# A change to a kernel

A Trainium2 kernel in Tile for eight cores. Each change is traced through the code before it is run; then its result is given, and at the end why.

## The inputs

From the reference program:

~~~python
kernel_name = 'mk_macaron_d1_jaxref_r8_a2d548'
~~~

The reference program's inputs, by name, type and shape, before any split over the cores:

~~~text
L0_attn_x: bfloat16 [16, 256, 128]
L0_attn_ln_w: bfloat16 [128]
L0_attn_ln_b: bfloat16 [128]
L0_attn_wq: bfloat16 [16, 128, 8]
L0_attn_wk: bfloat16 [16, 128, 8]
L0_attn_wv: bfloat16 [16, 128, 8]
L0_attn_wo: bfloat16 [128, 128]
L0_ffn_ln1_weight: bfloat16 [128]
L0_ffn_ln1_bias: bfloat16 [128]
L0_ffn_ln2_weight: bfloat16 [128]
L0_ffn_ln2_bias: bfloat16 [128]
L0_ffn_qkv_weight: bfloat16 [256, 128]
L0_ffn_proj_weight: bfloat16 [128, 128]
L0_ffn_router_weight: bfloat16 [128, 8]
L0_ffn_moe_w1: bfloat16 [8, 128, 512]
L0_ffn_moe_w2: bfloat16 [8, 512, 128]
~~~

## The kernel

This version passes the check below. Lines that stand in the diff are not repeated here, as marked.

~~~python
import numpy as np
import ml_dtypes
from contextlib import ExitStack
from concourse import bass, mybir
BF = mybir.dt.bfloat16
F32 = mybir.dt.float32
I32 = mybir.dt.int32
ALU = mybir.AluOpType
ACTF = mybir.ActivationFunctionType
AX = mybir.AxisListType
ET = mybir.EngineType
GROUPS = [list(range(8))]
EPS = 1e-5
NEG = -1.0e9
ISQ8 = 1.0 / (8.0 ** 0.5)
CAP = 1280.0
LO, HI = 1.0e-15, 1.0e15
LNEXP = "natural_log_exp_and_others"
def input_shard_spec():
    return {"L0_attn_x": (None, ("core_a", "core_b", "hbm"), None)}
class K:
    pass
def bc(ap, axis, n):
    u = ap.unsqueeze(axis)
    shape = list(u.shape)
    shape[axis] = n
    return u.broadcast_to(shape)
def const_table():
    p = np.arange(128)
    f = np.arange(128)
    cols = {}
    cols["ident"] = (f[None] == p[:, None])
    cols["kmask"] = ((f[None] >> 4) == ((p[:, None] >> 3) & 7))
    cols["vmask"] = ((f[None, :64] >> 3) == (p[:, None] >> 4))
    cols["cneg"] = np.where(f[None, :16] < (p[:, None] & 15), NEG, 0.0)
    cols["rmask"] = (f[None, :4] == (p[:, None] >> 5))
    i, r4, b8 = p >> 5, (p >> 3) & 3, p & 7
    t = 32 * r4 + 4 * b8 + i
    cols["tri"] = (t[:, None] <= t[None, :])
    cols["lt"] = ((f[None] >> 3) == (p[:, None] >> 3)) & (f[None] > p[:, None])
    cols["ssum"] = (f[None, :16] == (p[:, None] >> 3))
    cols["ga"] = ((f[None] >> 3) > (p[:, None] & 15))
    cols["gb"] = ((f[None] >> 3) == (p[:, None] & 15))
    cols["ones"] = np.ones((128, 1))
    cols["cm"] = (f[None, :8] > (p[:, None] >> 4))
    off, o = {}, 0
    for n, a in cols.items():
        off[n] = (o, o + a.shape[1])
        o += a.shape[1]
    return np.concatenate([np.asarray(a, np.float32) for a in cols.values()], 1).astype(ml_dtypes.bfloat16), off
def setup(k):
    nc, cp, ins = k.nc, k.const, k.ins
    tab, off = const_table()
    dram = nc.inline_tensor(tab, name="ctab")
    xt = k.work.tile([128, 4, 128], BF, name="xt")
    qk = cp.tile([128, 2, 128], BF, name="qkraw")
    ct = cp.tile([128, tab.shape[1]], BF, name="ctab_sb")
    lnb = cp.tile([128, 6], BF, name="lnb")
    pw = cp.tile([128, 128], BF, name="pwraw")
    k.wr = cp.tile([128, 8], BF, name="wr")
    k.w1 = cp.tile([128, 8, 512], BF, name="w1")
    k.w2 = cp.tile([128, 8, 4, 128], BF, name="w2")
    names = ["L0_ffn_ln1_weight", "L0_ffn_ln1_bias", "L0_ffn_ln2_weight", "L0_ffn_ln2_bias", "L0_attn_ln_w", "L0_attn_ln_b"]
    def lnload(q, j):
        q.dma_start(out=lnb[:, j : j + 1], in_=ins[names[j]].rearrange("(p o) -> p o", o=1))
    def wload(e):
        nc.sync.dma_start(out=k.w1[:, e : e + 2, :], in_=ins["L0_ffn_moe_w1"][e : e + 2].rearrange("e h f -> h e f"))
        nc.sync.dma_start(out=k.w2[:, e : e + 2, :, :], in_=ins["L0_ffn_moe_w2"][e : e + 2].rearrange("e (t p) h -> p e t h", p=128))
    nc.sync.dma_start(out=xt[:].rearrange("p a b -> p (a b)"), in_=ins["L0_attn_x"].rearrange("s (b i) h -> (s b) (i h)", i=4))
    nc.scalar.dma_start(out=ct[:], in_=dram[:, :])
    for n, (a, b) in off.items():
        setattr(k, n, ct[:, a:b])
    nc.sync.dma_start(out=qk[:], in_=ins["L0_ffn_qkv_weight"].rearrange("(a p) h -> p a h", p=128))
    lnload(nc.sync, 0)
    lnload(nc.sync, 1)
    nc.sync.dma_start(out=pw[:], in_=ins["L0_ffn_proj_weight"][:, :])
    wload(0)
    lnload(nc.sync, 2)
    lnload(nc.sync, 3)
    nc.sync.dma_start(out=k.wr[:], in_=ins["L0_ffn_router_weight"][:, :])
    for e in (2, 4, 6):
        wload(e)
    k.awo = cp.tile([128, 128], BF, name="awo")
    nc.sync.dma_start(out=k.awo[:], in_=ins["L0_attn_wo"][:, :])
    lnload(nc.sync, 4)
    lnload(nc.sync, 5)
    k.aw = []
    for n in ["L0_attn_wq", "L0_attn_wk", "L0_attn_wv"]:
        t = cp.tile([128, 16, 8], BF, name=n + "_s")
        nc.sync.dma_start(out=t[:], in_=ins[n].rearrange("h p e -> p h e"))
        k.aw.append(t[:].rearrange("p h e -> p (h e)"))
    k.wqm = cp.tile([128, 4, 128], BF, name="wqm")
    nc.gpsimd.memset(k.wqm[:], 0.0)
    for hh in range(4):
        o = k.wqm[:, hh, :].rearrange("p (g x e) -> p g x e", x=4, e=8)[:, :, hh, :]
        nc.gpsimd.tensor_copy(o, k.aw[0].rearrange("p (g x e) -> p g x e", x=4, e=8)[:, :, hh, :])
    k.wsrc = cp.tile([128, 512], BF, name="wsrc")
# ... lines 98 to 106 stand in the diff
    k.wqkv = cp.tile([128, 4, 64], BF, name="wqkv")
    def early():
        for a in range(2):
            pt = k.bank(6 + a, [128, 128], BF, "wt")
            nc.tensor.transpose(pt[:], qk[:, a, :], k.ident)
            nc.vector.tensor_copy(
                k.wqkv[:, :, 32 * a : 32 * a + 32].rearrange("p x (v d) -> p v x d", v=4),
                pt[:].rearrange("p (v x d) -> p v x d", v=4, x=4),
            )
    def late():
        nc.gpsimd.tensor_copy(k.lnv[:, 2:6], lnb[:, 2:6])
# ... lines 118 to 124 stand in the diff
        nc.scalar.copy(k.wp[:], pt[:])
        cmf = cp.tile([128, 1], F32, name="cmf")
        nc.gpsimd.tensor_copy(cmf[:], k.cm[:, bass.ds(k.pid, 1)])
        k.cmf = cmf
    def late2():
        k.gmat = cp.tile([128, 128], BF, name="gmat")
        nc.vector.scalar_tensor_tensor(k.gmat[:], k.gb, k.cmf[:], k.ga, ALU.mult, ALU.add)
    k.early, k.late, k.late2 = early, late, late2
    return xt
def warm(k, bank, n, cols=512, src=None):
    if k.safe:
        return
    t = k.bank(bank, [128, 512], F32, "warm")
    for _ in range(n):
        k.nc.tensor.matmul(t[:, 0:cols], k.wsrc[:, 0:128], (k.wsrc if src is None else src)[:, 0:cols], start=True, stop=True)
def affine_evac(k, dst, src, col, on_act):
    w, b = k.lnv[:, col : col + 1], k.lnv[:, col + 1 : col + 2]
    if on_act:
# ... lines 143 to 176 stand in the diff
    nm = wk.tile([128, 2, 2, 128], BF, name="nm", tag="nm")
    for p in range(2):
        sS = k.bank(4 + p, [128, 2, 128], F32, "sS")
        nc.tensor.matmul(sS[:], k.cmS, bc(k.ident, 1, 2), start=True, stop=False)
        for b in range(8):
            nc.tensor.matmul(
                sS[32 * (b % 4) : 32 * (b % 4) + 32, b // 4, :],
                qt[64 * p : 64 * p + 64, b].rearrange("h j s -> h (j s)"),
                kx[64 * p : 64 * p + 64, b].rearrange("h a t -> h (a t)"),
                start=False, stop=(b >= 4), tile_position=(64 * p, 32 * (b % 4)),
            )
        mx = k.small.tile([128, 2, 8], F32, name="mx", tag="mx")
        nc.vector.tensor_reduce(mx[:], sS[:].rearrange("h g (a t) -> h g a t", a=8), AX.X, ALU.max)
        for g in range(2):
            nc.vector.tensor_scalar(nm[:, p, g, :].rearrange("h (a t) -> h a t", a=8), bc(mx[:, g, :], 2, 16), -1.0, None, ALU.mult)
    return nm
def check(k, rl, col):
# ... lines 194 to 210 stand in the diff
        for p in range(2):
            T.transpose(pt[:, p, :], n[:, 2 * q + p, :], k.ident)
# ... lines 213 to 220 stand in the diff
        for x in range(2):
            for p in range(2):
                T.matmul(kvX[64 * p : 64 * p + 64, x, :], k.wqkv[:, 2 + x, :], lts[q][:, p].rearrange("h b s -> h (b s)"), start=True, stop=True)
        for x in range(2):
# ... lines 225 to 254 stand in the diff
                    kx[64 * p : 64 * p + 64, b].rearrange("h a t -> h (a t)"),
                    qts[q][64 * p : 64 * p + 64, b].rearrange("h j s -> h (j s)"),
                    start=False, stop=(b == 7 and not k.safe),
                )
            if k.safe:
                for g in range(2):
                    T.matmul(sT[:, 4 * g : 4 * g + 4, :], nm[:, p, g, :], k.ident, start=False, stop=(g == 1))
            A.activation(pT[:, p], sT[:], ACTF.Exp)
        pTs.append(pT)
    for q in range(2):
        vxt = wk.tile([128, 8, 8, 16], BF, name="vxt", tag="vxt%d" % q)
        V.tensor_tensor(vxt[:], bc(kvs[q][:, 1], 2, 8), km, ALU.mult)
        vxts.append(vxt)
    psls, psos, rls, ots = [], [], [], []
    vxs = []
    psvs = []
    for q in range(2):
        psv = k.bank(2 + q, [128, 8, 128], BF, "psv")
        for b in range(8):
            T.transpose(psv[:, b, :], vxts[q][:, b].rearrange("h a t -> h (a t)"), k.ident)
        psl = k.bank(5 if q == 0 else 7, [128, 8, 32], F32, "psl")
        for p in range(2):
            T.matmul(psl[64 * p : 64 * p + 64], k.vmask, pTs[q][:, p], start=True, stop=True)
        rl = wk.tile([128, 8, 32], F32, name="rl", tag="rl%d" % q)
        A.activation(rl[:], psl[:], ACTF.Ln)
        A.activation(rl[:], rl[:], ACTF.Exp, scale=-1.0)
        vx = wk.tile([128, 8, 128], BF, name="vx", tag="vx%d" % q)
        V.tensor_copy(vx[:], psv[:])
        rls.append(rl)
        vxs.append(vx)
    psps = [None] * 4
    def hres(i):
        psps[i] = k.bank(i, [128, 128], F32, "psp")
        T.matmul(psps[i][:], k.ident, h[:, i, :], start=True, stop=False)
    hres(0)
    hres(1)
    for q in range(2):
        pso = k.bank(4 if q == 0 else 6, [128, 8, 32], F32, "pso")
        for p in range(2):
            for b in range(8):
                T.matmul(pso[64 * p : 64 * p + 64, b, :], vxs[q][:, b, 64 * p : 64 * p + 64], pTs[q][:, p, b, :], start=True, stop=True)
        ot = wk.tile([128, 32, 8], BF, name="ot", tag="ot%d" % q)
        V.tensor_tensor(ot[:].rearrange("h m b -> h b m"), pso[:], rls[q][:], ALU.mult)
        ots.append(ot)
    hres(2)
    hres(3)
    for q in range(2):
        for p in range(2):
            i = 2 * q + p
            for j in range(2):
                T.matmul(
                    psps[i][:],
                    ots[q][64 * p : 64 * p + 64, 16 * j : 16 * j + 16, :].rearrange("h s b -> h (s b)"),
                    k.wp[64 * p : 64 * p + 64, j, :],
                    start=False, stop=(j == 1),
                )
    src2 = [t[:] for t in psps]
    mv2 = k.small.tile([128, 4, 2], F32, name="mv2", tag="mv")
    n2 = wk.tile([128, 4, 128], BF, name="n2", tag="n")
    xTs, p1s, acts = [], {}, {}
    lg = k.small.tile([128, 4, 8], F32, name="lg", tag="lg")
    acc = wk.tile([128, 4, 128], F32, name="acc", tag="acc")
    pr = []
    def h1(it):
        half, e = it // 8, it % 8
        p1s[it] = k.bank(6 if it % 2 == 0 else 4, [128, 4, 256], F32, "p1")
        for ft in range(4):
            T.matmul(p1s[it][:, ft, :], k.w1[:, e, 128 * ft : 128 * ft + 128], xTs[half], start=True, stop=True)
    def gelu(it):
        acts[it] = k.actp.tile([128, 4, 256], BF, name="act", tag="act")
        A.activation(acts[it][:], p1s[it][:], ACTF.Gelu)
    def residual(q):
# ... lines 327 to 333 stand in the diff
        affine_evac(k, xT[:], pt2[:], 2, False)
        xTs.append(xT[:].rearrange("h a b -> h (a b)"))
        if q == 0:
            residual(0)
# ... lines 338 to 355 stand in the diff
        V.max(m8[:, i, :], lg[:, i, :])
    sel = k.small.tile([128, 4, 8], BF, name="sel", tag="sel")
    V.tensor_tensor(sel[:], lg[:], m8[:, :, 1:2].broadcast_to([128, 4, 8]), ALU.is_ge)
    df = k.small.tile([128, 4], F32, name="df", tag="df")
    V.tensor_tensor(df[:], m8[:, :, 0], m8[:, :, 1], ALU.subtract)
    residual(1)
    if late2 is not None:
        late2()
    pc = k.bank(0, [128, 8], F32, "pc")
    for i in range(4):
        T.matmul(pc[0:16, :], k.ssum, sel[:, i, :], start=(i == 0), stop=(i == 3))
    cnt = wk.tile([16, 8], BF, name="cnt", tag="cnt")
    V.tensor_copy(cnt[:], pc[0:16, :])
# ... lines 369 to 375 stand in the diff
    wa = k.small.tile([128, 4, 8], F32, name="wa", tag="wa")
    V.tensor_tensor(wa[:], lg[:], m8[:, :, 0:1].broadcast_to([128, 4, 8]), ALU.is_ge)
    V.tensor_tensor(wa[:], wa[:], bc(th[:], 2, 8), ALU.mult)
    wb = k.small.tile([128, 4, 8], F32, name="wb", tag="wb")
    V.tensor_tensor(wb[:], sel[:], bc(w2h[:], 2, 8), ALU.mult)
    V.tensor_tensor(wa[:], wa[:], wb[:], ALU.add)
    pre = k.small.tile([128, 5, 8], BF, name="pre", tag="pre")
    V.memset(pre[:, 0, :], 0.0)
    for i in range(4):
        V.tensor_tensor(pre[:, i + 1, :], pre[:, i, :], sel[:, i, :], ALU.add)
    cw = k.small.tile([128, 4, 8], F32, name="cw", tag="cw")
    def weights():
        prk = k.bank(0, [128, 4, 8], F32, "prk")
        T.matmul(prk[:], k.lt, bc(pre[:, 4, :], 1, 4), start=True, stop=False)
        T.matmul(prk[:], k.ident, pre[:, 0:4, :], start=False, stop=False)
        T.matmul(prk[:], k.gmat[:], bc(cnta[:], 1, 4), start=False, stop=True)
        V.scalar_tensor_tensor(cw[:].rearrange("p a b -> p (a b)"), prk[:].rearrange("p a b -> p (a b)"), CAP, wa[:].rearrange("p a b -> p (a b)"), ALU.is_lt, ALU.mult)
    pys, outs = {}, [wk.tile([128, 2, 128], BF, name="xo", tag="xo%s%d" % (tag, q)) for q in range(2)]
    def ymm(it):
        e = it % 8
        if it < 14:
            if it % 2 == 0:
                pys[it] = k.bank(1 + (it // 2) % 3, [128, 4, 128], F32, "py")
            py = [pys[it - it % 2][:, 2 * (it % 2) + p, :] for p in range(2)]
        elif it == 14:
            py = [t[:, p, :] for t in [k.bank(2, [128, 2, 128], F32, "py")] for p in range(2)]
        else:
            py = [k.bank(b, [128, 128], F32, "py")[:] for b in (3, 0)]
        for p in range(2):
            for ft in range(4):
                T.matmul(py[p], acts[it][:, ft, 128 * p : 128 * p + 128], k.w2[:, e, ft, :], start=(ft == 0), stop=(ft == 3))
        return py
    def combine(it, py):
        half, e = it // 8, it % 8
        for p in range(2):
            i = 2 * half + p
# ... lines 412 to 426 stand in the diff
                combine(*x)
            held = []
# ... lines 429 to 434 stand in the diff
                V.tensor_scalar(bad[:], k.ok[:], 0.5, None, ALU.is_lt)
            if it == 12:
                ps = k.bank(0, [16, 12], F32, "ps")
                T.matmul(ps[:], k.ssum, bad[:], start=True, stop=True)
                bsum = wk.tile([16, 12], BF, name="bsum", tag="bsum")
                V.tensor_copy(bsum[:], ps[:])
                bada = wk.tile([128, 12], BF, name="bada", tag="bada")
                allgather(k, bada[:], bsum[:], "R p f -> S (R p) f")
            if it == 14:
                pf = k.bank(0, [1, 12], F32, "pf")
                T.matmul(pf[:], k.ones, bada[:], start=True, stop=True)
                fl = wk.tile([1, 13], F32, name="fl", tag="fl")
                V.tensor_scalar(fl[:, 0:12], pf[:], 0.5, 0.0, ALU.is_gt, ALU.max, accum_out=fl[:, 12:13])
# ... lines 448 to 520 stand in the diff
        for s in range(2):
            for r in range(4):
                ro = slice(32 * r, 32 * r + 32)
                for t in range(2):
                    nk = 128 * (t + 1)
                    pM = k.bank(5 if (r + t) % 2 == 0 else 0, [128, 4, 256], F32, "pM")
                    for hh in range(4):
                        T.matmul(pM[:, hh, 0:nk], qxs[s][ro, hh, 128 * t : 128 * t + 128], kTs[s][ro, 0:nk], start=(hh % 2 == 0), stop=False, tile_position=(32 * r, 0))
                        T.matmul(pM[:, hh, nk - 128 : nk], k.trm[:], k.ident, start=False, stop=(hh % 2 == 1))
                    V.tensor_reduce(mxa[:, 2 * s + t, 4 * r : 4 * r + 4], pM[:, :, 0:nk], AX.X, ALU.max)
        nma = wk.tile([128, 4, 16], BF, name="nma", tag="nma")
        V.tensor_scalar(nma[:], mxa[:], -1.0, None, ALU.mult)
    def shift(u, pS):
        s, r = u // 4, u % 4
        for hh in range(4):
            T.matmul(pS[:, 256 * hh : 256 * hh + 128], k.ident, k.trm[:], start=False, stop=False)
            for t in range(2):
                neg = nma[:, 2 * s + t, 4 * r + hh : 4 * r + hh + 1].broadcast_to([128, 128])
                T.matmul(pS[:, 256 * hh + 128 * t : 256 * hh + 128 * t + 128], neg, k.ident, start=False, stop=(t == 1 and hh % 2 == 1))
        for hh in range(4):
            neg = nma[:, 2 * s + 1, 4 * r + hh : 4 * r + hh + 1].broadcast_to([128, 128])
            T.matmul(pS[:, 1024 + 128 * hh : 1152 + 128 * hh], k.ident, k.trm[:], start=False, stop=False)
            T.matmul(pS[:, 1024 + 128 * hh : 1152 + 128 * hh], neg, k.ident, start=False, stop=(hh == 3))
    def scores(u):
# ... lines 545 to 551 stand in the diff
        for h2 in range(2):
            T.matmul(pS[:, 512 * h2 : 512 * h2 + 512].rearrange("p (h c) -> p h c", h=2), lhs[:, 0:128], rhs[:, 2 * h2 : 2 * h2 + 2, :], start=True, stop=not k.safe, **tp)
        T.matmul(pS[:, 1024:1536].rearrange("p (h c) -> p h c", h=4), lhs[:, 128:256], rhs[:, :, 128:256], start=True, stop=not k.safe, **tp)
# ... lines 555 to 566 stand in the diff
        eA, eB = es[u]
        V.tensor_tensor(eA[:, :, 0:128], eA[:, :, 0:128], tri, ALU.mult)
        V.tensor_tensor(eB, eB, tri, ALU.mult)
# ... lines 570 to 627 stand in the diff
    tiles = lambda ts: [t[:, p, :] for t in ts for p in range(2)]
# ... lines 629 to 637 stand in the diff
        allgather(k, every[:], f2(t[:]), "R (s b) f -> S (s R) b f", sizes={"b": 8})
        if q == 0:
            nc.sync.dma_start(out=ov[q], in_=every[:])
# ... lines 641 to 648 stand in the diff
    k = K()
    k.nc, k.tc, k.ins = nc, tc, ins
    out = outs[0]
    with ExitStack() as es:
        k.const = es.enter_context(tc.sbuf_pool(name="const", bufs=1))
        k.work = es.enter_context(tc.sbuf_pool(name="work", bufs=1))
        k.small = es.enter_context(tc.sbuf_pool(name="small", bufs=2))
        k.actp = es.enter_context(tc.sbuf_pool(name="actp", bufs=7))
        k.expp = es.enter_context(tc.sbuf_pool(name="expp", bufs=4))
        k.psum = es.enter_context(tc.psum_pool(name="psum", bufs=1))
        k.nb = 0
        def bank(b, shape, dt, name):
            k.nb += 1
            return k.psum.tile(shape, dt, name="%s_%d" % (name, k.nb), offset=2048 * b)
        k.bank = bank
        k.pid = nc.gpsimd.partition_id()
        k.safe = False
        with tc.manual_schedule(engines={ET.PE, ET.Activation, ET.DVE}):
            xt = setup(k)
            layers(k, xt, out, (k.early, k.late, k.late2))
        rerun = nc.values_load(k.flag[0:1, 0:1], min_val=0, max_val=1)
        with tc.If(rerun > 0):
            k.safe = True
            k.cmS = k.const.tile([128, 8, 16], BF, name="cmS")
            nc.vector.tensor_copy(k.cmS[:], bc(k.cneg, 1, 8))
            k.cmS = k.cmS[:].rearrange("p a s -> p (a s)")
            k.trm = k.const.tile([128, 128], BF, name="trm")
            nc.vector.tensor_scalar(k.trm[:], k.tri, -NEG, NEG, ALU.mult, ALU.add)
            layers(k, xt, out, (None, None, None))
~~~

## The check

Each version is built for the chip and then run in the instruction-level simulator with its race detector on. The run must end, and the outputs must be finite and agree with the reference within bounds. A version can fail by a data race, a semaphore race, a deadlock, NaN or inf, wrong values, a read of memory that it has not written, or a refusal by the build. The simulator fills memory that was never written with NaN and refuses most reads of bytes that still belong to an earlier tile. Tile gives a tile its slot at its first write; tiles of one tag take their slots in the order in which the code first writes them, while other ready work may be reordered; a deadlock over slots is found when the kernel is built.

## Change 1, to the kernel above

~~~diff
--- before.py
+++ after.py
@@ -98,9 +98,10 @@
     nc.vector.memset(k.wsrc[:], 0.0)
     warm(k, 4, 8)
     k.ok = cp.tile([128, 12], F32, name="ok")
-    k.eps = cp.tile([128, 2], F32, name="epsc")
+    k.eps = cp.tile([128, 6], F32, name="epsc")
     nc.vector.memset(k.eps[:, 0:1], EPS)
     nc.vector.memset(k.eps[:, 1:2], EPS * EPS)
+    nc.vector.memset(k.eps[:, 2:6], -0.5)
     nc.scalar.preload_act_table_set(LNEXP)
     k.lnv = cp.tile([128, 6], F32, name="lnv")
     nc.gpsimd.tensor_copy(k.lnv[:, 0:2], lnb[:, 0:2])
@@ -118,7 +119,7 @@
         k.wp = cp.tile([128, 2, 128], BF, name="wp")
         pwp = cp.tile([128, 2, 64], BF, name="pwperm")
         nc.gpsimd.tensor_copy(pwp[:].rearrange("p j (v d) -> p j v d", v=8), pw[:].rearrange("p (v j d) -> p j v d", v=8, j=2))
-        pt = k.bank(6, [128, 2, 128], BF, "wt")
+        pt = k.bank(2, [128, 2, 128], BF, "wt")
         for j in range(2):
             for p in range(2):
                 nc.tensor.transpose(pt[64 * p : 64 * p + 64, j, :], pwp[:, j, :], k.ident)
@@ -143,34 +144,27 @@
         k.nc.scalar.activation(dst, src, ACTF.Identity, bias=b, scale=w)
     else:
         k.nc.vector.tensor_scalar(dst, src, w, b, ALU.mult, ALU.add)
-def layernorm(k, src, mv, n, fused, name, mid=None):
-    nc = k.nc
-    V, A = nc.vector, nc.scalar
-    j = 1 if fused else 0
-    st = k.small.tile([128, 4, 6], F32, name=name + "st", tag="st")
-    rr = k.small.tile([128, 4], F32, name=name + "rr", tag="rr")
-    def rstd(a, b):
-        A.activation(rr[:, a:b], mv[:, a:b, 1], ACTF.Ln, bias=k.eps[:, j : j + 1], scale=(1.0 + EPS) if fused else 1.0)
-        A.activation(rr[:, a:b], rr[:, a:b], ACTF.Exp, scale=-0.5)
-    def norm(i):
-        V.tensor_scalar(n[:, i, :], src[i], mv[:, i, 0:1], rr[:, i : i + 1], ALU.subtract, ALU.mult)
-    for q in range(2):
-        for p in range(2):
-            V.bn_stats(st[:, 2 * q + p, :], src[2 * q + p])
-        for p in range(2):
-            V.bn_aggr(mv[:, 2 * q + p, :], st[:, 2 * q + p, :])
-        if q == 0:
-            rstd(0, 2)
-    if mid is not None:
-        mid()
-    norm(0)
-    norm(1)
-    rstd(2, 4)
-    return rr, norm
+class LayerNorm:
+    def __init__(self, k, src, mv, n, fused, name):
+        self.k, self.src, self.mv, self.n, self.j = k, src, mv, n, 1 if fused else 0
+        self.st = k.small.tile([128, 4, 6], F32, name=name + "st", tag="st")
+        self.rr = k.small.tile([128, 4], F32, name=name + "rr", tag="rr")
+    def stats(self, q):
+        V = self.k.nc.vector
+        for i in (2 * q, 2 * q + 1):
+            V.bn_stats(self.st[:, i, :], self.src[i])
+        for i in (2 * q, 2 * q + 1):
+            V.bn_aggr(self.mv[:, i, :], self.st[:, i, :])
+    def rstd(self, q):
+        A, rr, j = self.k.nc.scalar, self.rr[:, 2 * q : 2 * q + 2], self.j
+        A.activation(rr, self.mv[:, 2 * q : 2 * q + 2, 1], ACTF.Ln, bias=self.k.eps[:, j : j + 1], scale=(1.0 + EPS) if j else 1.0)
+        A.activation(rr, rr, ACTF.Exp, scale=-0.5)
+    def norm(self, i):
+        self.k.nc.vector.tensor_scalar(self.n[:, i, :], self.src[i], self.mv[:, i, 0:1], self.rr[:, i : i + 1], ALU.subtract, ALU.mult)
 def rstd0(k, mv):
     r0 = k.small.tile([128, 4], F32, name="r0", tag="r0")
-    k.nc.scalar.activation(r0[:], mv[:, :, 1], ACTF.Ln, bias=k.eps[:, 0:1], scale=1.0)
-    k.nc.scalar.activation(r0[:], r0[:], ACTF.Exp, scale=-0.5)
+    k.nc.gpsimd.tensor_scalar(r0[:], mv[:, :, 1], EPS, None, ALU.add)
+    k.nc.gpsimd.tensor_tensor(r0[:], r0[:], k.eps[:, 2:6], ALU.pow)
     return r0
 def neg_row_max(k, kx, qt):
     nc, wk = k.nc, k.work
@@ -194,17 +188,25 @@
     t = k.small.tile(list(rl.shape), F32, name="ck", tag="ck%d" % rl.shape[1])
     k.nc.vector.tensor_scalar(t[:], rl, LO, 1.0, ALU.is_gt, ALU.min, accum_out=k.ok[:, col : col + 1])
     k.nc.vector.tensor_scalar(t[:], rl, HI, 1.0, ALU.is_lt, ALU.min, accum_out=k.ok[:, col + 1 : col + 2])
-def ffn(k, xs, tag, send, early=None, late=None, late2=None):
+def ffn(k, xs, tag, send, early=None, late=None, late2=None, tail=None):
     nc, wk = k.nc, k.work
     V, A, G, T = nc.vector, nc.scalar, nc.gpsimd, nc.tensor
     mv = k.small.tile([128, 4, 2], F32, name="mv", tag="mv")
     n = wk.tile([128, 4, 128], BF, name="n", tag="n")
     if tag == "2":
-        warm(k, 5, 14, 128, src=xs[0])
-    _, norm = layernorm(k, xs, mv, n, True, "l0", mid=early)
-    norm(2)
-    norm(3)
-    warm(k, 5, 3, 256)
+        warm(k, 5, 9)
+    ln = LayerNorm(k, xs, mv, n, True, "l0")
+    ln.stats(0)
+    ln.rstd(0)
+    ln.stats(1)
+    if early is not None:
+        early()
+    ln.norm(0)
+    ln.norm(1)
+    ln.rstd(1)
+    ln.norm(2)
+    ln.norm(3)
+    warm(k, 5, 2)
     lts = []
     for q in range(2):
         pt = k.bank(q, [128, 2, 128], BF, "pt")
@@ -213,8 +215,11 @@
         lt = wk.tile([128, 2, 8, 16], BF, name="ltr", tag="ltr%d" % q)
         affine_evac(k, lt[:], pt[:].rearrange("h p (s b) -> h p b s", b=8), 0, q == 0)
         lts.append(lt)
-        warm(k, 6, 2, 256)
-    kvs, qts = [], []
+        if q == 0:
+            warm(k, 6, 1, 256)
+    km = bc(k.kmask.rearrange("h (a t) -> h a t", t=16), 1, 8)
+    cm = bc(bc(k.cneg, 1, 2), 1, 8)
+    kvs, qts, kxs, sTs = [], [], [], {}
     for q in range(2):
         kvX = k.bank(2 + q, [128, 2, 128], F32, "kvX")
         qY = k.bank(4 + q, [128, 2, 128], F32, "qY")
@@ -225,30 +230,35 @@
             for p in range(2):
                 T.matmul(qY[64 * p : 64 * p + 64, x, :], k.wqkv[:, x, :], lts[q][:, p].rearrange("h b s -> h (b s)"), start=True, stop=True)
         kv = wk.tile([128, 2, 8, 16], BF, name="kv", tag="kv%d" % q)
-        V.tensor_copy(kv[:].rearrange("h x b t -> h x (b t)"), kvX[:])
+        kvo = kv[:].rearrange("h x b t -> h x (b t)")
+        if q == 0:
+            V.tensor_copy(kvo, kvX[:])
+        else:
+            A.copy(kvo, kvX[:])
         qt = wk.tile([128, 8, 2, 16], BF, name="qt", tag="qt%d" % q)
         A.activation(qt[:].rearrange("h b j s -> h j b s"), qY[:].rearrange("h j (b s) -> h j b s", s=16), ACTF.Copy, scale=ISQ8)
+        kx = wk.tile([128, 8, 8, 16], BF, name="kx", tag="kx%d" % q)
+        V.tensor_tensor(kx[:], bc(kv[:, 0], 2, 8), km, ALU.mult)
         kvs.append(kv)
         qts.append(qt)
+        kxs.append(kx)
+    for q, p in ((0, 0), (0, 1), (1, 0), (1, 1)):
+        sTs[q, p] = k.bank((6 + p) if q == 0 else p, [128, 8, 32], F32, "sT")
+        T.matmul(sTs[q, p][:], k.ident, cm, start=True, stop=False)
     r0 = rstd0(k, mv)
     h = wk.tile([128, 4, 128], BF, name="h", tag="h")
     for i in range(4):
         G.tensor_scalar(h[:, i, :], xs[i], mv[:, i, 0:1], r0[:, i : i + 1], ALU.subtract, ALU.mult)
     if late is not None:
         late()
-    warm(k, 7, 4, 512)
-    km = bc(k.kmask.rearrange("h (a t) -> h a t", t=16), 1, 8)
-    cm = bc(bc(k.cneg, 1, 2), 1, 8)
     pTs, vxts = [], []
     for q in range(2):
-        kx = wk.tile([128, 8, 8, 16], BF, name="kx", tag="kx%d" % q)
-        V.tensor_tensor(kx[:], bc(kvs[q][:, 0], 2, 8), km, ALU.mult)
+        kx = kxs[q]
         pT = wk.tile([128, 2, 8, 32], BF, name="pT", tag="pT%d" % q)
         if k.safe:
             nm = neg_row_max(k, kx, qts[q])
         for p in range(2):
-            sT = k.bank((6 + p) if q == 0 else p, [128, 8, 32], F32, "sT")
-            T.matmul(sT[:], k.ident, cm, start=True, stop=False)
+            sT = sTs[q, p]
             for b in range(8):
                 T.matmul(
                     sT[:, b, :],
@@ -327,7 +337,7 @@
         for i in (2 * q, 2 * q + 1):
             V.scalar_tensor_tensor(acc[:, i, :], psps[i][:], 0.5, xs[i], ALU.mult, ALU.add)
     def after(q):
-        pt2 = k.bank(5 - q, [128, 2, 128], BF, "pt2")
+        pt2 = k.bank(5 if q == 0 else 1, [128, 2, 128], BF, "pt2")
         for p in range(2):
             T.transpose(pt2[:, p, :], n2[:, 2 * q + p, :], k.ident)
         xT = wk.tile([128, 2, 128], BF, name="xT", tag="xT%d" % q)
@@ -338,18 +348,25 @@
             warm(k, 7, 2, 256)
             h1(0)
             gelu(0)
+            h1(1)
+            gelu(1)
         else:
             pr.append(k.bank(0, [128, 4, 8], F32, "pr"))
             for i in range(4):
                 T.matmul(pr[0][:, i, :], xTs[i // 2][:, 128 * (i % 2) : 128 * (i % 2) + 128], k.wr[:], start=True, stop=True)
             V.tensor_copy(lg[:], pr[0][:])
-            h1(1)
     warm(k, 7, 6, 512)
-    rr2, norm2 = layernorm(k, src2, mv2, n2, False, "l2")
+    ln2 = LayerNorm(k, src2, mv2, n2, False, "l2")
+    ln2.stats(0)
+    ln2.rstd(0)
+    ln2.stats(1)
+    ln2.norm(0)
+    ln2.norm(1)
+    ln2.rstd(1)
     A.preload_act_table(ACTF.Gelu)
+    ln2.norm(2)
     after(0)
-    norm2(2)
-    norm2(3)
+    ln2.norm(3)
     after(1)
     m8 = k.small.tile([128, 4, 8], F32, name="m8", tag="m8")
     for i in range(4):
@@ -369,7 +386,9 @@
     cnta = wk.tile([128, 8], BF, name="cnta", tag="cnta")
     allgather(k, cnta[:], cnt[:], "R p f -> S (R p) f")
     th = k.small.tile([128, 4], F32, name="th", tag="th")
+    h1(2)
     A.activation(th[:], df[:], ACTF.Tanh, scale=0.5)
+    gelu(2)
     w2h = k.small.tile([128, 4], F32, name="w2h", tag="w2h")
     V.tensor_scalar(w2h[:], th[:], -0.25, 0.25, ALU.mult, ALU.add)
     V.tensor_scalar(th[:], th[:], 0.5, None, ALU.mult)
@@ -412,15 +431,14 @@
             V.scalar_tensor_tensor(outs[half][:, p, :] if e == 7 else acc[:, i, :], py[p], cw[:, i, e : e + 1], acc[:, i, :], ALU.mult, ALU.add)
         if e == 7:
             send(half, outs[half])
-    gelu(1)
     held = []
     for it in range(16):
-        if it + 2 < 16:
+        if 0 < it < 14:
             h1(it + 2)
         held.append((it, ymm(it)))
-        if it + 2 < 16:
+        if 0 < it < 14:
             gelu(it + 2)
-        if it == 5:
+        if it == 4:
             weights()
         if it >= 5 and (it % 2 == 1 or it >= 14):
             for x in held:
@@ -429,6 +447,8 @@
         if it in (7, 9) and not k.safe:
             q = it // 2 - 3
             check(k, rls[q][:].rearrange("h b m -> h (b m)"), (0 if tag == "1" else 8) + 2 * q)
+        if it == 13 and tail is not None:
+            tail()
         if tag == "2" and not k.safe:
             if it == 11:
                 bad = k.small.tile([128, 12], BF, name="bad", tag="bad")
@@ -448,73 +468,100 @@
                 k.flag = wk.tile([1, 1], I32, name="flag")
                 V.tensor_copy(k.flag[:], fl[:, 12:13])
     A.preload_act_table_set(LNEXP)
-def attention(k, xs, send):
+class AttentionState:
+    pass
+def attention_begin(k, rows):
+    a = AttentionState()
+    a.pairs = [t[:] for t in rows]
+    a.xs = [t[:, p, :] for t in rows for p in range(2)]
+    a.mv = k.small.tile([128, 4, 2], F32, name="mva", tag="mva")
+    a.n = k.work.tile([128, 4, 128], BF, name="na", tag="na")
+    a.ln = LayerNorm(k, a.xs, a.mv, a.n, True, "la")
+    a.ln.stats(0)
+    k.attn = a
+def attention(k, send):
     nc, wk = k.nc, k.work
     V, A, G, T = nc.vector, nc.scalar, nc.gpsimd, nc.tensor
-    mv = k.small.tile([128, 4, 2], F32, name="mva", tag="mv")
-    n = wk.tile([128, 4, 128], BF, name="na", tag="n")
-    warm(k, 5, 16, 128, src=xs[0])
-    _, norm = layernorm(k, xs, mv, n, True, "la")
-    norm(2)
-    norm(3)
-    warm(k, 5, 2, 512)
+    xs, mv, n, ln, pairs = k.attn.xs, k.attn.mv, k.attn.n, k.attn.ln, k.attn.pairs
+    vas = []
+    for s in range(2):
+        va = wk.tile([128, 2, 16, 9], BF, name="va", tag="va%d" % s)
+        G.memset(va[:, :, :, 8:9], 1.0)
+        vas.append(va)
+    warm(k, 5, 4)
     lts = []
-    for a in range(2):
+    def turn(a):
         pt = k.bank(a, [128, 2, 128], BF, "pta")
         for i2 in range(2):
             T.transpose(pt[:, i2, :], n[:, 2 * a + i2, :], k.ident)
         lt = wk.tile([128, 4, 2, 32], BF, name="lta", tag="ltr%d" % a)
         affine_evac(k, lt[:].rearrange("h x i c -> h i x c"), pt[:].rearrange("h i (x c) -> h i x c", c=32), 4, a == 0)
         lts.append(lt[:].rearrange("h x i c -> h x (i c)"))
-    r0 = rstd0(k, mv)
-    if not k.safe:
-        warm(k, 6, 2, 256)
     pk = k.bank(4, [128, 2, 2, 2, 64], F32, "pk")
-    pv = k.bank(0, [128, 4, 128], F32, "pv")
-    qxs, kTs, vas, kms = [], [], [], []
-    for s in range(2):
-        for a in range(2):
-            T.matmul(pk[:, s, :, a, :], k.aw[1], lts[a][:, 2 * s : 2 * s + 2, :], start=True, stop=True)
-        pq = [k.bank(2 - s, [128, 2, 2, 2, 64], F32, "pq"), k.bank(3, [128, 2, 2, 2, 64], F32, "pq")]
+    pqs = {}
+    def project(s, a):
+        if a == 0:
+            pqs[s] = [k.bank(b, [128, 2, 2, 2, 64], F32, "pq") for b in ((2, 3) if s == 0 else (1, 0))]
+        T.matmul(pk[:, s, :, a, :], k.aw[1], lts[a][:, 2 * s : 2 * s + 2, :], start=True, stop=True)
         for hh in range(4):
-            for a in range(2):
-                T.matmul(pq[hh // 2][:, hh % 2, :, a, :], k.wqm[:, hh, :], lts[a][:, 2 * s : 2 * s + 2, :], start=True, stop=True)
-        kT = wk.tile([128, 256], BF, name="kT", tag="kT%d" % s)
-        qx = wk.tile([128, 2, 512], BF, name="qx", tag="qx%d" % s)
-        f1 = lambda ap: ap.rearrange("h s t a c -> h (s t a c)")
-        A.copy(kT[:], pk[:, s].rearrange("h t a c -> h (t a c)"))
-        if s == 0:
-            V.tensor_scalar(qx[:, 0, :], f1(pq[0][:]), ISQ8, None, ALU.mult)
-            A.activation(qx[:, 1, :], f1(pq[1][:]), ACTF.Copy, scale=ISQ8)
-        else:
-            for x in range(2):
-                V.tensor_scalar(qx[:, x, :], f1(pq[x][:]), ISQ8, None, ALU.mult)
-        for t in (2 * s, 2 * s + 1):
+            T.matmul(pqs[s][hh // 2][:, hh % 2, :, a, :], k.wqm[:, hh, :], lts[a][:, 2 * s : 2 * s + 2, :], start=True, stop=True)
+    ln.rstd(0)
+    ln.norm(0)
+    ln.norm(1)
+    turn(0)
+    ln.stats(1)
+    ln.rstd(1)
+    ln.norm(2)
+    ln.norm(3)
+    project(0, 0)
+    warm(k, 6, 7)
+    turn(1)
+    project(0, 1)
+    project(1, 0)
+    project(1, 1)
+    kTs = [wk.tile([128, 256], BF, name="kT", tag="kT%d" % s) for s in range(2)]
+    qx0 = [wk.tile([128, 2, 512], BF, name="qx", tag="qx%d" % s) for s in range(2)]
+    kms = [wk.tile([128, 4, 256], BF, name="kmr", tag="kmr%d" % s) for s in range(2)]
+    qxs = [qx[:].rearrange("h x c -> h (x c)").rearrange("h (n c) -> h n c", n=4) for qx in qx0]
+    f1 = lambda ap: ap.rearrange("h s t a c -> h (s t a c)")
+    def kmask(u):
+        s, r = u // 4, u % 4
+        if u:
+            V.tensor_scalar(kms[s][:, r, :], kTs[s][:], k.rmask[:, r : r + 1], None, ALU.mult)
+    A.copy(kTs[0][:], pk[:, 0].rearrange("h t a c -> h (t a c)"))
+    V.tensor_scalar(qx0[0][:, 0, :], f1(pqs[0][0][:]), ISQ8, None, ALU.mult)
+    A.activation(qx0[0][:, 1, :], f1(pqs[0][1][:]), ACTF.Copy, scale=ISQ8)
+    kmask(1)
+    V.tensor_scalar(qx0[1][:, 0, :], f1(pqs[1][0][:]), ISQ8, None, ALU.mult)
+    A.activation(qx0[1][:, 1, :], f1(pqs[1][1][:]), ACTF.Copy, scale=ISQ8)
+    A.copy(kTs[1][:], pk[:, 1].rearrange("h t a c -> h (t a c)"))
+    kmask(2)
+    kmask(3)
+    def values():
+        pv = k.bank(3, [128, 4, 128], F32, "pv")
+        for t in range(4):
             for a in range(2):
                 T.matmul(pv[64 * a : 64 * a + 64, t, :], lts[a][:, t, :], k.aw[2], start=True, stop=True)
-        va = wk.tile([128, 2, 16, 9], BF, name="va", tag="va%d" % s)
-        G.memset(va[:, :, :, 8:9], 1.0)
-        A.copy(va[:, :, :, 0:8], pv[:, 2 * s : 2 * s + 2].rearrange("p t (h d) -> p t h d", d=8))
-        km = wk.tile([128, 4, 256], BF, name="kmr", tag="kmr%d" % s)
-        kTs.append(kT)
-        qxs.append(qx[:].rearrange("h x c -> h (x c)").rearrange("h (n c) -> h n c", n=4))
-        vas.append(va)
-        kms.append(km)
-    def kmask(u):
-        s, r = u // 4, u % 4
-        if r:
-            V.tensor_scalar(kms[s][:, r, :], kTs[s][:], k.rmask[:, r : r + 1], None, ALU.mult)
-    kmask(1)
-    kmask(2)
-    kmask(3)
-    res = wk.tile([128, 4, 128], F32, name="res", tag="res")
+        for s in range(2):
+            V.tensor_copy(vas[s][:, :, :, 0:8], pv[:, 2 * s : 2 * s + 2].rearrange("p t (h d) -> p t h d", d=8))
+    r0 = rstd0(k, mv)
+    res = wk.tile([128, 4, 128], BF, name="res", tag="h")
     for i in range(4):
         G.tensor_scalar(res[:, i, :], xs[i], mv[:, i, 0:1], r0[:, i : i + 1], ALU.subtract, ALU.mult)
-        G.tensor_tensor(res[:, i, :], res[:, i, :], xs[i], ALU.add)
     ot = wk.tile([128, 4, 2, 2, 32], BF, name="ota", tag="ota")
     tri = bc(k.tri, 1, 4)
-    pos = [k.bank(3, [128, 2, 16, 9], F32, "po"), k.bank(4, [128, 2, 16, 9], F32, "po")]
+    pos = {}
+    def pob(u):
+        if u == 7 and not k.safe:
+            if 2 not in pos:
+                pos[2] = k.bank(3, [128, 2, 4, 9], F32, "po")
+            return pos[2], 12
+        s = u // 4
+        if s not in pos:
+            pos[s] = k.bank(3 + s, [128, 2, 16, 9], F32, "po")
+        return pos[s], 0
     ons = [wk.tile([128, 2, 16, 8], BF, name="on", tag="on%d" % s) for s in range(2)]
+    rls = [wk.tile([128, 2, 16], F32, name="rla", tag="rla%d" % s) for s in range(2)]
     es = {}
     if k.safe:
         mxa = wk.tile([128, 4, 16], F32, name="mxa", tag="mxa")
@@ -545,7 +592,7 @@
         s, r = u // 4, u % 4
         qx = qxs[s]
         pS = k.bank(5 if u % 2 == 0 else 0, [128, 1536], F32, "pS")
-        if r == 0:
+        if u == 0:
             lhs, rhs, tp = kTs[s][0:32, :], qx[0:32], dict(tile_position=(0, 0))
         else:
             lhs, rhs, tp = kms[s][:, r, :], qx, {}
@@ -555,12 +602,14 @@
         if k.safe:
             shift(u, pS)
         ex = k.expp.tile([128, 1536], BF, name="ex", tag="ex")
+        eA = ex[:, 0:1024].rearrange("p (h c) -> p h c", h=4)
         if u == 7:
-            A.activation(ex[:, 0:1024], pS[:, 0:1024], ACTF.Exp)
+            pA = pS[:, 0:1024].rearrange("p (h c) -> p h c", h=4)
+            A.activation(eA[:, :, 0:128], pA[:, :, 0:128], ACTF.Exp)
             A.activation(ex[:, 1024:1536], pS[:, 1024:1536], ACTF.Exp)
+            A.activation(eA[:, :, 128:256], pA[:, :, 128:256], ACTF.Exp)
         else:
             A.activation(ex[:], pS[:], ACTF.Exp)
-        eA = ex[:, 0:1024].rearrange("p (h c) -> p h c", h=4)
         eB = ex[:, 1024:1536].rearrange("p (h c) -> p h c", h=4)
         es[u] = (eA, eB)
     def masks(u):
@@ -570,58 +619,72 @@
     def pvmm(u):
         s, r = u // 4, u % 4
         eA, eB = es[u]
-        po, va = pos[s], vas[s]
+        (po, h0), va = pob(u), vas[s]
         for hh in range(4):
             hd = 4 * r + hh
-            T.matmul(po[:, 0, hd, :], eA[:, hh, 0:128], va[:, 0, hd, :], start=True, stop=True)
+            T.matmul(po[:, 0, hd - h0, :], eA[:, hh, 0:128], va[:, 0, hd, :], start=True, stop=True)
         for hh in range(4):
             hd = 4 * r + hh
-            T.matmul(po[:, 1, hd, :], eA[:, hh, 128:256], va[:, 0, hd, :], start=True, stop=False)
-            T.matmul(po[:, 1, hd, :], eB[:, hh, :], va[:, 1, hd, :], start=False, stop=True)
-    def normalise(s, h0, h1):
-        po = pos[s]
-        rl = k.small.tile([128, 2, 16], F32, name="rla", tag="rla")
-        V.reciprocal(rl[:, :, h0:h1], po[:, :, h0:h1, 8])
-        if not k.safe:
-            check(k, rl[:].rearrange("p a b -> p (a b)"), 4 + 2 * s)
-        V.tensor_tensor(ons[s][:, :, h0:h1, :], po[:, :, h0:h1, 0:8], bc(rl[:, :, h0:h1], 3, 8), ALU.mult)
+            T.matmul(po[:, 1, hd - h0, :], eB[:, hh, :], va[:, 1, hd, :], start=True, stop=False)
+            T.matmul(po[:, 1, hd - h0, :], eA[:, hh, 128:256], va[:, 0, hd, :], start=False, stop=True)
+    def normalise(s, u, a, b):
+        po, h0 = pob(u)
+        V.reciprocal(rls[s][:, :, a:b], po[:, :, a - h0 : b - h0, 8])
+        V.tensor_tensor(ons[s][:, :, a:b, :], po[:, :, a - h0 : b - h0, 0:8], bc(rls[s][:, :, a:b], 3, 8), ALU.mult)
     def finish(s):
-        pt2 = k.bank(3 + s, [128, 2, 128], BF, "pto")
+        pt2 = k.bank(3 if s == 0 else 5, [128, 2, 128], BF, "pto")
         for t in range(2):
             T.transpose(pt2[:, t, :], ons[s][:, t].rearrange("p h d -> p (h d)"), k.ident)
         V.tensor_copy(ot[:, :, s, :, :].rearrange("p i t c -> p t i c"), pt2[:].rearrange("p t (i c) -> p t i c", i=4))
+    pws = []
+    def residual(x):
+        pws.append(k.bank(6 + x, [128, 2, 128], F32, "pwo"))
+        T.matmul(pws[x][:], k.ident, pairs[x], start=True, stop=False)
+        T.matmul(pws[x][:], k.ident, res[:, 2 * x : 2 * x + 2, :], start=False, stop=False)
     scores(0)
+    values()
     scores(1)
     for u in range(8):
         if u < 6:
             scores(u + 2)
         masks(u)
-        if u < 3:
-            kmask(u + 5)
+        if u < 4:
+            kmask(u + 4)
+        if u == 7:
+            warm(k, 5, 2)
         pvmm(u)
         if u == 4:
-            normalise(0, 0, 16)
+            normalise(0, 0, 0, 16)
         if u == 5:
             finish(0)
-    normalise(1, 0, 16)
+            warm(k, 5, 3)
+            residual(0)
+            residual(1)
+    normalise(1, 4, 0, 12)
+    normalise(1, 7, 12, 16)
+    warm(k, 0, 4, 256)
     finish(1)
+    x2s = []
     for x in range(2):
-        pw = k.bank(x, [128, 2, 128], F32, "pwo")
         for i in range(2):
-            T.matmul(pw[:, i, :], ot[:, 2 * x + i].rearrange("p s t c -> p (s t c)"), k.awo[:], start=True, stop=True)
+            T.matmul(pws[x][:, i, :], ot[:, 2 * x + i].rearrange("p s t c -> p (s t c)"), k.awo[:], start=False, stop=(i == 1))
         x2 = wk.tile([128, 2, 128], BF, name="x2", tag="x2s%d" % x)
-        V.tensor_tensor(x2[:], pw[:], res[:, 2 * x : 2 * x + 2, :], ALU.add)
-        send(x, x2)
+        (V.tensor_copy if x == 0 else A.copy)(x2[:], pws[x][:])
+        x2s.append(x2)
+    send(x2s)
+    if not k.safe:
+        for s in range(2):
+            check(k, rls[s][:].rearrange("p a b -> p (a b)"), 4 + 2 * s)
 def allgather(k, dst, src, pattern, sizes=None):
     with k.tc.collective(replica_groups=GROUPS, shared_outs=[dst], sems=1) as cc:
         (recv,) = cc.sems
         inc = cc.remote_dma_broadcast_einops(dst, src, remote_sem=recv, repeat=pattern, sizes=sizes)
         cc.wait_inc(recv, inc, acquire=[dst])
-def alltoall(k, src, dst, pattern):
-    with k.tc.collective(replica_groups=GROUPS, shared_outs=[dst], sems=1) as cc:
-        (recv,) = cc.sems
-        inc = cc.remote_dma_broadcast_einops(dst, src, remote_sem=recv, rearrange=pattern, sizes={"b": 8})
-        cc.wait_inc(recv, inc, acquire=[dst])
+def alltoall(k, moves, pattern):
+    with k.tc.collective(replica_groups=GROUPS, shared_outs=[d for _, d in moves], sems=len(moves)) as cc:
+        incs = [cc.remote_dma_broadcast_einops(d, s, remote_sem=r, rearrange=pattern, sizes={"b": 8}) for r, (s, d) in zip(cc.sems, moves)]
+        for r, inc, (_, d) in zip(cc.sems, incs, moves):
+            cc.wait_inc(r, inc, acquire=[d])
 def layers(k, xt, out, hooks):
     nc, tc = k.nc, k.tc
     f2 = lambda ap: ap.rearrange("p a b -> p (a b)")
@@ -629,9 +692,9 @@
     rows = [k.work.tile([128, 2, 128], BF, name="x1r", tag="x1r%d" % q) for q in range(2)]
     back = [k.work.tile([128, 2, 128], BF, name="x2r", tag="x2r%d" % q) for q in range(2)]
     def to_rows(q, t):
-        alltoall(k, f2(t[:]), f2(rows[q][:]), "R (S s b) f -> S (s R b) f")
-    def to_columns(q, t):
-        alltoall(k, f2(t[:]), f2(back[q][:]), "R (s S b) f -> S (R s b) f")
+        alltoall(k, [(f2(t[:]), f2(rows[q][:]))], "R (S s b) f -> S (s R b) f")
+    def to_columns(ts):
+        alltoall(k, [(f2(t[:]), f2(back[q][:])) for q, t in enumerate(ts)], "R (s S b) f -> S (R s b) f")
     ov = out.rearrange("s (r b q f) h -> q (s r) b (f h)", r=8, b=8, q=2)
     def store(q, t):
         every = k.work.tile([128, 8, 256], BF, name="every", tag="every%d" % q)
@@ -641,8 +704,8 @@
         else:
             nc.sync.dma_start(out=ov[q, :, 0:4], in_=every[:, 0:4])
             nc.scalar.dma_start(out=ov[q, :, 4:8], in_=every[:, 4:8])
-    ffn(k, [xt[:, i, :] for i in range(4)], "1", to_rows, *hooks)
-    attention(k, tiles(rows), to_columns)
+    ffn(k, [xt[:, i, :] for i in range(4)], "1", to_rows, *hooks, tail=lambda: attention_begin(k, rows))
+    attention(k, to_columns)
     ffn(k, tiles(back), "2", store)
 def kernel(tc, ins, outs):
     nc = tc.nc
~~~

### Trace

1. Hunks in order.
- setup: `k.eps` grows from 2 to 6 columns, with `-0.5` in 2:6.
- late: `pt` moves from bank 6 to bank 2.
- LayerNorm becomes a class with `stats`, `rstd` and `norm`; `rstd0` moves to GpSimd with `ALU.pow`.
- ffn head: explicit LN order, shorter warms, `A.copy` for kv 1, `kx` earlier, and four `sT` tiles seeded early in banks 6, 7, 0, 1.
- ffn middle: `pt2` in bank 5 or 1; h1/gelu 1 and 2 are hoisted; `weights()` runs at it 4; `tail()` runs at it 13.
- attention: new projection order and banks, `values()`, `kmask(u+4)`, `res` in bf16 under tag `h`, `po` split in three, and the residual accumulated in banks 6 and 7.
- `alltoall` takes a list of moves with one semaphore each; `layers` passes `tail`.

2. `k.eps`: the DVE memsets write columns 0:1, 1:2 and 2:6, which are all six. `rstd` reads 0 or 1; `rstd0` reads 2:6 as [128,4] fp32 against `r0` [128,4]. `mv[:, :, 1]` is also [128,4] in SBUF, so GpSimd touches no PSUM. The result is (var+EPS)^-0.5 on a positive base, as before. The Trainium skill does not say whether `pow` runs on GpSimd; some risk stays.

3. LayerNorm in ffn: stats(0), rstd(0), stats(1), norm 0 and 1, rstd(1), norm 2 and 3. stats(q) fills `mv[2q:2q+2]`, rstd(q) fills `rr[2q:2q+2]`, and norm(i) reads rr[i]. Each norm follows its rstd. Tags `st` and `rr` have two slots; the sequence l0, l2, la has the first one dead before the third is written.

4. Do the early `sT` tiles collide? Bank 6 held early's `wt` and a warm, bank 7 held `wt`, and banks 0 and 1 held `pt`, read by `affine_evac` for q 0 and 1. All of those come earlier in program order. late's transposes now use bank 2, whose kvX(0) was read by `V.tensor_copy(kvo...)`, and psv(0) comes after the `k.wp` copy. qY uses 4 and 5; on the safe path `sS` uses 4 and 5 after it. Each `sT` bank sees one start=True and then its eight b matmuls, with no foreign start in between. The has_written bits survive.

5. psp(0) and psp(1) take banks 0 and 1 after the q=1 Exps. psl uses 5 and 7, with 7 free after Exp(0,1). pso uses 4 and 6. These close.

6. after(0): `pt2` is in bank 5 and is evacuated; residual(0) reads psps 0 and 1; h1(0) takes banks 6-7 and h1(1) takes 4-5. Bank 4's pso was read by the `ot` multiply. after(1) puts `pt2` in bank 1: has psps[1] had its last read? Its readers are stats, norm(1) and residual(0), all issued earlier. `pr` in bank 0 closes likewise. norm(3) still reads psps[3] in bank 3, which nothing reuses before residual(1).

7. Expert loop: h1 runs for 0, 1 and 2 outside the loop, then it=1..13 gives 3..15, each once; gelu matches. At it=1, h1(3) needs banks 4-5, freed by gelu(1). At it=13, h1(15) follows gelu(13). `actp` has 7 slots; at it=1, acts 0 to 3 are the most alive. py uses banks 1, 2, 3 for it 0-5 and is combined at it=5; `weights()` at 4 puts prk in bank 0 after pc's copy, so `cw` exists before the first combine.

8. tail at it=13: stats(0) reads rows[0]. Who writes it? combine(7) sends half 0, and `held` is emptied at it=7. Every core sends before its own it 13, so the DVE wait does not form a cycle. `mva` and `na` are new tags. rows[1] arrives from combine(15) and is read by stats(1) in attention, after that send.

9. Projection: turn(0) uses bank 0; pqs[0] uses 2 and 3, whose py 14/15 are combined. turn(1) uses bank 1; pqs[1] takes 1 and 0 at project(1,0), after both evacuations in program order. pk is 512 fp32, one bank. Every matmul there starts and stops alone, so the clears cost no sums. `values()` puts pv in bank 3 after the ACT read of pqs[0][1]. pS(0) spans 5-7; pS(1) spans 0-2, all read into qx by then.

10. kmask: kms[0] slots 1, 2, 3 are written before the loop. In the loop u=0 writes kmask(4), which is kms[1] slot 0, because the guard is now `if u`. scores(4) runs at u=2 and reads it. kmask(5) at u=1 precedes scores(5) at u=3; kmask(7) at u=3 precedes scores(7) at u=5. Only u=0 uses the 32-row form. `rmask[:,0:1]` leaves the same 32 rows for u=4.

11. po: pos[0] is in bank 3 after pv is copied, and pos[1] in bank 4 after the pk copies. finish(0) at u=5 reuses bank 3 after normalise at u=4; pos[2] at u=7 comes after `pt2`'s copy. Heads 12..15 map to 0..3, within the 4-head tile; normalise(1,7,12,16) reads 0:4. Safe mode keeps pos[1] with h0=0. The swapped eB/eA order still starts once and stops once per head. For u=7 the three Exps cover all 1536 columns.

12. Banks 6 and 7 for `pwo`: scores(6) is issued at u=4 and its Exp precedes residual at u=5; scores(7) occupies 0-2. Does a later start hit 6 or 7? warm at u=7 and finish(1) use bank 5, and warm(0,4,256) uses bank 0. The sum is pairs + res + projection, as before except for res rounded to bf16. Tag `h` has the same shape, and `hres` is finished with the old tile; ffn 2's h comes after residual's reads.

13. ex tiles: u, u+1 and u+2 are live, three of four slots. Safe `pM` uses banks 5-6 and 0-1, after qx was read and before scores; bank 3 is untouched.

14. alltoall: two moves, two semaphores, each waited with its own inc and acquiring its own destination. `check` for attention moves after the send; `rls` is fully written, and columns 4..7 of `ok` precede the `bad` read at it 11. All hooks and `tail` bind properly.

15. Forecast: nothing found fails. The riskiest new access is the accumulation held open in banks 6 and 7 from u=5; it is closed by the later tiles naming only banks 5, 0 and 3. What is left is the GpSimd `pow` and the bf16 `res`. A pass is expected.

Verdict before the run: it passes the check (chance of passing: 80 in 100).

### Result

The version passed the check.

## Why change 1 passed

A near version deadlocked:

~~~text
concourse.bass_interp.DeadlockException: Deadlock detected!
Tile wt_16_274 (needed by I-275, InstMatmult from kernel.py::125) is waiting for a slot of tag 'offset=12288 bytes=2048 bufs=1 align_bytes=32' of pool 'psum' (bufs=1); all of that tag's slots are held by sT_12_254.
If the tiles on a line above must be live at the same time, raise bufs= for their tag or give some of them another tag.
If tiles on the same bytes must be live at the same time, give one of them other bytes, for example with offset= or a larger ring window.
Core 0, ins I-276, InstMatmult from kernel.py::125 deadlocked waiting for instruction I-275, InstMatmult from kernel.py::125 to start in instruction I-276
[cut]
~~~

From that version to this one:

~~~diff
--- before.py
+++ after.py
@@ -120,5 +120,5 @@
         pwp = cp.tile([128, 2, 64], BF, name="pwperm")
         nc.gpsimd.tensor_copy(pwp[:].rearrange("p j (v d) -> p j v d", v=8), pw[:].rearrange("p (v j d) -> p j v d", v=8, j=2))
-        pt = k.bank(6, [128, 2, 128], BF, "wt")
+        pt = k.bank(2, [128, 2, 128], BF, "wt")
         for j in range(2):
             for p in range(2):
~~~

The easiest place to break is the early seeding of the score tiles. The loop with `sTs[q, p] = k.bank((6 + p) if q == 0 else p, ...)` now runs before `late()`, so the (0, 0) tile holds bank 6 from its seed matmul until the later `b` matmuls and `A.activation(pT[:, p], sT[:], ACTF.Exp)`. Those stand after `late()`.

In the near version `late()` still took `pt = k.bank(6, ...)`. The message shows the result: `wt_16_274` waits for the slot at `offset=12288`, which is 2048 x 6, held by `sT_12_254`. PE is scheduled in the written order, so the transposes wait for a release that needs PE instructions behind them. The build finds that cycle, by the message's one-slot rule (`bufs=1`), and no program results.

The changed line, `pt = k.bank(2, [128, 2, 128], BF, "wt")`, names a bank whose last tile is kvX for q = 0. Its reader `V.tensor_copy(kvo, kvX[:])` is written earlier, and psv for q = 0 takes bank 2 only after `nc.scalar.copy(k.wp[:], pt[:])`. Banks 6, 7, 0 and 1 are the seeded ones; kvX and qY use 2 to 5. In the old kernel bank 6 was safe because sT was first written after `late()`.

On a chip. No chip run of this version is shown, and a pass in the simulator leaves that open.

The trace in hindsight. The forecast was right. Step 4 decided it: it put late's transposes in bank 2, behind the kvX(0) copy and ahead of psv(0), though it did not say that bank 6 would have deadlocked.

Two statements are false, and neither changes the forecast. Step 1 says "shorter warms": `warm(k, 5, 14, 128, src=xs[0])` became `warm(k, 5, 9)` and `warm(k, 5, 3, 256)` became `warm(k, 5, 2)`, which are fewer matmuls but more columns (4608 against 1792, and 1024 against 768). Step 7 says "at it=1, acts 0 to 3 are the most alive": `ymm(0)`, the last reader of act 0, is written before `h1(3)` and `gelu(3)`, so at most three are alive there. Step 13's three live `ex` tiles are right, since `scores(u + 2)` is written before `pvmm(u)`. Step 8's "`held` is emptied at it=7" is right too, since 7 is odd and at least 5.

The run settles the builder's and simulator's acceptance of GpSimd `pow` and of bf16 `res` within the bounds.

To carry over. When the first write of a PSUM tile is hoisted above other code, list every tile placed at the same bank between that write and the hoisted tile's last read; with one slot per bank and a fixed engine order, such a tile deadlocks the build if the engine that writes it must get past it to reach instructions that the hoisted tile's release still needs.
